# A change to a kernel

A Trainium2 kernel in raw Bass. Each change is traced through the code before it is run; then its result is given, and at the end why.

## The inputs

From the reference program:

~~~python
kernel_name = 'mk_prb_d2_jaxref_r4_28a8d3'
~~~

The reference program's inputs, by name, type and shape:

~~~text
L0_attn_hidden_states: float32 [4, 512, 512]
L0_attn_position_ids: int32 [4, 512]
L0_attn_q_w: float32 [512, 512]
L0_attn_k_w: float32 [512, 512]
L0_attn_v_w: float32 [512, 512]
L0_attn_o_w: float32 [512, 512]
L0_attn_W1: float32 [32, 16, 16]
L0_attn_b1: float32 [32, 1, 16]
L0_attn_ttt_norm_weight: float32 [32, 16]
L0_attn_ttt_norm_bias: float32 [32, 16]
L0_attn_ttt_lr_weight: float32 [32, 1, 512]
L0_attn_ttt_lr_bias: float32 [32, 1]
L0_attn_learnable_token_idx: float32 [16]
L0_attn_post_norm_weight: float32 [512]
L0_attn_post_norm_bias: float32 [512]
L0_ffn_gate_w: float32 [1408, 512]
L0_ffn_up_w: float32 [1408, 512]
L0_ffn_down_w: float32 [512, 1408]
L0_ffn_gate_s: float32 [1408]
L0_ffn_up_s: float32 [1408]
L0_ffn_down_s: float32 [512]
L1_attn_W_DKV: float32 [512, 128]
L1_attn_b_DKV: float32 [128]
L1_attn_W_UK: float32 [128, 2048]
L1_attn_b_UK: float32 [2048]
L1_attn_W_UV: float32 [128, 2048]
L1_attn_b_UV: float32 [2048]
L1_attn_W_DQ: float32 [512, 384]
L1_attn_b_DQ: float32 [384]
L1_attn_W_UQ: float32 [384, 2048]
L1_attn_b_UQ: float32 [2048]
L1_attn_W_QR: float32 [128, 64]
L1_attn_W_KR: float32 [128, 64]
L1_attn_W_O: float32 [2048, 512]
L1_attn_b_O: float32 [512]
L1_ffn_gate_up_proj: float32 [4, 512, 1024]
L1_ffn_down_proj: float32 [4, 512, 512]
~~~

## The kernel

This version passes the check below. Parts that the changes do not touch are left out, as marked.

~~~python
import concourse.bass as bass
from concourse import mybir
from contextlib import ExitStack
import numpy as np
F32 = mybir.dt.float32
F32R = mybir.dt.float32r
ALU = mybir.AluOpType
ACT = mybir.ActivationFunctionType
X_AXIS = mybir.AxisListType.X
P = 128
HID = 512
NF = HID // P
# ... lines 13 to 17 left out
NH, HD, CHUNK = 32, 16, 16
# ... lines 19 to 34 left out
class Chain:
    def __init__(self, eng, sem):
        self.eng, self.sem, self.n = eng, sem, 0
    def link(self, ins):
        self.n += 1
        ins.then_inc(self.sem, 1)
        self.eng.wait_ge(self.sem, self.n)
# ... lines 42 to 47 left out
def build(nc, A, out):
    with ExitStack() as outer:
        def sb_in(stack):
            return lambda name, shape, dt=F32: stack.enter_context(nc.sbuf_tensor(name, shape, dt))
        sem = lambda name: outer.enter_context(nc.semaphore(name))
        banks = [outer.enter_context(nc.psum_tensor(f"bank{i}", [P, TB], F32)) for i in range(8)]
# ... lines 54 to 65 left out
        HX, NX = HID // 2, NH // 2
        scratch = lambda n, shape: nc.dram_tensor(n, shape, F32, kind="Internal").ap()
        cst_dram = scratch("cst_scratch", [NSTEP, BATCH, 2, CHUNK, HX])
        lr_dram = scratch("lr_scratch", [BATCH, NSTEP, CHUNK, 2, NX])
        xs_pc = scratch("xn_pieces", [NTB, P, 2, NF, TB])
        gr_dram = scratch("grad_scratch", [NSUPER, SUPER, 2 * BATCH, HX])
        THIRDS = ((0, 4), (4, 8), (8, 11))
        def ffn_order():
            order = [("gate", 0, 0)]
            for a, (lo, hi) in enumerate(THIRDS):
# ... lines 76 to 79 left out
                order += [("down", a, o) for o in range(NF)]
# ... lines 81 to 83 left out
        width = lambda job: THIRDS[job[1]][1] - THIRDS[job[1]][0] if job[0] == "down" else NF
        fw_pc = scratch("ffn_pieces", [NPC, P, 2, NF, P])
        def raw_piece(job):
            kind, a, i = job
            if kind == "down":
# ... lines 89 to 100 left out
        w2_tile, s_sum = s0("w2_tile", [P, HX]), s0("s_sum", [P, HX])
        w_init = s0("w_init", [P, NF, HD])
        lr = s0("lr", [P, NSTEP, NX])
        ff_sc = s0("ffn_scales", [P, 2, NI])
        hd = lambda ap: ap.rearrange("p (x d) -> p x d", d=HD)
        over_d = lambda ap: ap.unsqueeze(2).broadcast_to([P, NX, HD])
        with ExitStack() as st:
# ... lines 108 to 122 left out
            m16, m4 = s("m16", [P, NX]), s("m4", [P, NF])
            loads = [(ident[:], A["ident"]), (bd16[:], A["bd16"]), (cols[:], A["cols"]), (w_row[:], bcast_rows(A["ttt_w_row"], HID)),
                     (b_row[:], bcast_rows(A["ttt_b_row"], HID)), (lrb[:], bcast_rows(A["lr_b"], NH)), (tokr[:], bcast_rows(A["tok_idx"], CHUNK)),
                     (invp[:], bcast_rows(A["inv_pos"], CHUNK)), (same[:], A["same_chunk"]), (past[:], A["past_chunk"]),
                     (w2_tile[:], A["ttt_w_tile"]), (s_sum[:], A["b1_tile"]), (w_init[:], A["W1_rows"].rearrange("p (g d) -> p g d", g=NF)),
# ... lines 128 to 147 left out
            for i, (kind, k) in enumerate(pieces):
                if kind == "kvw":
                    raws += [(i, fm(A["k_wT_natural"])[:, k, :]), (i, fm(A["v_wT"])[:, k, :])]
                elif kind == "ffn":
# ... lines 152 to 154 left out
            raw_of = [[r for r, (i, _) in enumerate(raws) if i == j] for j in range(len(pieces))]
# ... lines 156 to 166 left out
            ev_count = lambda J: sum(on_act(i) == on_act(J) for i in range(J + 1))
# ... lines 168 to 170 left out
            with nc.Block() as block:
                @block.sync
                def _(sp):
# ... lines 174 to 204 left out
                    def store_cst(t):
                        for m in range(NF):
                            q = NF * t + m
                            sp.wait_ge(cst_done, q + 1)
                            for e in range(2):
                                sp.dma_start(cst_dram[8 * m:8 * m + 8, t, e, :, :],
                                             cs[:, q % NCS, e * HX:(e + 1) * HX]).then_inc(cst_out[q % NCS], 16)
# ... lines 212 to 241 left out
                def _(pool):
# ... lines 243 to 253 left out
                    for t in range(NTB):
# ... lines 255 to 257 left out
                        for m in range(NF):
                            q = NF * t + m
                            pool.wait_ge(ev_dve, ev_count(job_at(t, "V", m)))
                            nc.gpsimd.tensor_tensor(cs[:, q % NCS, :], cs[:, q % NCS, :], w_row[:], ALU.mult).then_inc(cst_done, 1)
# ... lines 262 to 320 left out
                def _(act):
# ... lines 322 to 333 left out
                    def squares(t):
                        for k in range(NF):
# ... lines 336 to 338 left out
                            elif t >= 1:
# ... lines 340 to 387 left out
                    for m in range(NF):
                        q = NF * (NTB - 1) + m
                        act.wait_ge(cst_done, q + 1)
                        for e in range(2):
                            act.dma_start(cst_dram[8 * m:8 * m + 8, NTB - 1, e, :, :],
                                          cs[:, q % NCS, e * HX:(e + 1) * HX]).then_inc(cst_out[q % NCS], 16)
                @block.vector
                def _(dve):
                    ch = Chain(dve, setup)
                    def sum_x(t):
# ... lines 398 to 400 left out
                        for i in range(1, NF):
# ... lines 402 to 405 left out
                            nc.vector.tensor_tensor(x_sum[:], a, x_sb[:, i, :], ALU.add).then_inc(xsum_done, 1)
# ... lines 407 to 414 left out
                    def sum_squares(t):
                        if t >= 1:
                            dve.wait_ge(var_ready, t)
                        for i in range(1, NF):
# ... lines 419 to 422 left out
                            nc.vector.tensor_tensor(v_sum[:], a, sq[:, i % 2, :], ALU.add).then_inc(vsum_done, 1)
                    def normalize(t):
# ... lines 425 to 428 left out
                        for k in range(NF):
                            nc.vector.tensor_tensor(xc[:, k, :], xc[:, k, :], std[:], ALU.mult).then_inc(y_done, 1)
                    def scan_constants():
                        dve.wait_ge(pc_in, 16 * len(loads))
                        ch.link(nc.vector.tensor_tensor(tokr[:], tokr[:], invp[:], ALU.add))
                        ch.link(nc.vector.tensor_scalar_max(tokr[:], tokr[:], 0.0))
                        ch.link(nc.vector.tensor_scalar_mul(ntok15[:], tokr[:, CHUNK - 1:CHUNK], -1.0))
                        ch.link(nc.vector.tensor_tensor(
                            same[:].rearrange("p (c i) -> p c i", i=CHUNK), same[:].rearrange("p (c i) -> p c i", i=CHUNK),
                            tokr[:].unsqueeze(1).broadcast_to([P, P // CHUNK, CHUNK]), ALU.mult))
                        ch.link(nc.vector.tensor_scalar(past[:], past[:], ntok15[:], None, ALU.mult))
                        ch.link(nc.vector.tensor_tensor(t_mask[:], past[:], same[:], ALU.subtract))
                        ch.link(nc.vector.tensor_tensor(w2_tile[:], w2_tile[:], w2_tile[:], ALU.mult))
                        ch.link(nc.vector.tensor_scalar_mul(avg16[:], bd16[:], 1.0 / HD))
                        ch.link(nc.vector.reduce_sum(m4[:], w_init[:], axis=X_AXIS))
                        ch.link(nc.vector.scalar_tensor_tensor(out=w_init[:], in0=m4[:].unsqueeze(2).broadcast_to([P, NF, HD]),
                                                               scalar=-1.0 / HD, in1=w_init[:], op0=ALU.mult, op1=ALU.add))
                        ch.link(nc.vector.reduce_sum(m16[:], hd(s_sum[:]), axis=X_AXIS))
                        ch.link(nc.vector.scalar_tensor_tensor(out=hd(s_sum[:]), in0=over_d(m16[:]), scalar=-1.0 / HD,
                                                               in1=hd(s_sum[:]), op0=ALU.mult, op1=ALU.add))
                    def rates(t):
                        dve.wait_ge(pc_in, 16 * len(loads))
                        dve.wait_ge(lrt_ready, t + 1)
                        nc.vector.tensor_tensor(lr_raw[:, NF * t:NF * t + NF, :], banks[7][:, 0:NF * NH].rearrange("p (m h) -> p m h", h=NH),
                                                lrb[:].unsqueeze(1).broadcast_to([P, NF, NH]), ALU.add).then_inc(lrt_done, 1)
# ... lines 454 to 460 left out
                    for t in range(NTB):
# ... lines 462 to 475 left out
                        for kind in kinds(t)[1:]:
                            for j in range(NF):
# ... lines 478 to 480 left out
                                    nc.vector.tensor_copy(q_t[:, j, t * TB:(t + 1) * TB], banks[J % 4][:]).then_inc(ev_dve, 1)
                                else:
                                    q = NF * t + j
                                    if q >= NCS:
                                        dve.wait_ge(cst_out[q % NCS], 32 * (q // NCS))
                                    nc.vector.tensor_tensor(cs[:, q % NCS, :], b_row[:], banks[J % 4][:], ALU.add).then_inc(ev_dve, 1)
                            if kind == kinds(t)[1] and t + 1 < NTB:
                                normalize(t + 1)
                            if kind == kinds(t)[1] and t == NTB - 1:
                                dve.wait_ge(sig_done, 1)
                                nc.vector.tensor_scalar_mul(lr_raw[:], lr_raw[:], 1.0 / HD).then_inc(sig_done, 1)
                        if t == 0:
                            scan_constants()
        with ExitStack() as st:
            s = sb_in(st)
            NWP, LAG = 5, 9
            xs = s("xs", [P, 2, NF, TB], F32R)
            fw = s("ffn_w", [P, NWP, 2, NF, P], F32R)
            hid_hi, hid_lo = s("hid_hi", [P, 4, TB], F32R), s("hid_lo", [P, 4, TB], F32R)
            silu_g, up_sb, hid, dn_sb = [s(n, [P, 2, TB]) for n in ("silu_g", "up_sb", "hid", "down_sb")]
            acc = s("ff_acc", [P, NF, TB])
            kz = s("kz", [P, 2, NF * BATCH, 2, CHUNK])
            ktz = s("ktz", [P, HID])
            wx = s("w_x", [P, NF * BATCH, NF, HD])
            wc, wsx = s("w_snap", [P, 2, HX]), s("w_snap_x", [P, BATCH, P])
            s_z = s("s_snap", [P, 2, HID])
            cst = s("cst", [P, 2, HX])
            w_sb, t1, t2 = [s(n, [P, HX]) for n in ("w_state", "t1", "t2")]
            sqz = t2
            three = s("gx_gt_xh", [P, 3, HX])
            gx, gt, xh = three[:, 0, :], three[:, 1, :], three[:, 2, :]
            sg, sg_bd, sg_tok = s("sg", [P, 2, HX]), s("sg_bd", [P, BATCH, HX]), s("sg_tok", [P, HX])
            st_v, st_s, st_r, st_f, st_m = [s("st_" + n, [P, NX]) for n in "vsrfm"]
            st3 = s("st_3", [P, 3, NX])
            warm = s("warm", [P, 1])
            st_a, st_b, st_x = st3[:, 0, :], st3[:, 1, :], st3[:, 2, :]
            grad_j = s("grad_j", [P, BATCH, 2, HX])
            grad_bd = s("grad_bd", [P, 2, NF, 2, 2, HD])
            q_bd = s("q_bd", [P, 2, 2, SUPER])
            pt = s("pt", [P, 2, NF, 2, SUPER])
            o_sb, o_sq, o_std = [s(n, [P, TB]) for n in ("o_sb", "o_sq", "o_std")]
            o_y = o_std
            zbank, obank, psp, fb = banks[0], banks[1], banks[2:6], banks[6:8]
            delta = zbank[:, HX:2 * HX]
            names = ("w_done z_ready sq_done var_done std_done sg_done sgbd_dve sgbd_act ssum_done d_done wx_dve wx_act snap_done sz_done wsx_done "
                     "kz_done kt_ready kt_done qbd_done gbd_done p_ready pt_done o_done base_done ocopy_done osq_done ovar_ready ostd_done orec_done "
                     "oxh_done oy_done oq_done chain zero_done f_ready ev_gate ev_up ev_down prod_done hhi_done hlo_done acc_done "
                     "grad_in xs_in acc_in acc_out")
            (w_done, z_ready, sq_done, var_done, std_done, sg_done, sgbd_dve, sgbd_act, ssum_done, d_done, wx_dve, wx_act, snap_done, sz_done, wsx_done,
             kz_done, kt_ready, kt_done, qbd_done, gbd_done, p_ready, pt_done, o_done, base_done, ocopy_done, osq_done, ovar_ready, ostd_done, orec_done,
             oxh_done, oy_done, oq_done, own, zero_done, f_ready, ev_gate, ev_up, ev_down, prod_done, hhi_done, hlo_done, acc_done,
             grad_in, xs_in, acc_in, acc_out) = [sem("ttt_" + x) for x in names.split()]
            wx_zero = sem("ttt_wx_zero")
            cst_in = [sem("ttt_cst_in0"), sem("ttt_cst_in1")]
            grad_out = [sem("ttt_grad_out0"), sem("ttt_grad_out1")]
            fw_in = [sem(f"ttt_fw_in{i}") for i in range(NWP)]
            NPART = NSUPER * NF * BATCH
            NGR = NSUPER * NF
            END = LAG + NPART // 2 + 3
            span = lambda S, b: slice(b * SEQ + S * SUPER, b * SEQ + (S + 1) * SUPER)
            at = lambda p: (p // (NF * BATCH), p // BATCH % NF, p % BATCH)
            parts_at = lambda n: [p for p in (2 * (n - LAG), 2 * (n - LAG) + 1) if 0 <= p < NPART]
            closes_at = lambda n: (n - LAG - 2) // 2 if n >= LAG + 2 and (n - LAG) % 2 == 0 and (n - LAG - 2) // 2 < NGR else None
            finish_at = lambda n: closes_at(n - 1)
            opens_at = lambda n: (n - LAG) // 2 if n >= LAG and (n - LAG) % 2 == 0 and (n - LAG) // 2 < NGR else None
            JOBS = [(t,) + job for t in range(NTB) for job in JOBS_T]
            trips = [width(job) for job in JOBS_T] * NTB
            first = [sum(trips[:j]) for j in range(len(JOBS) + 1)]
            NTRIP = first[-1]
            share = lambda n: (11, 3, 2, 2) if n < LAG else (8, 2, 2, 1) if n < NSTEP else (2, 2, 1, 1)
            bounds = [0]
            for n in range(END):
                for c in share(n):
                    bounds.append(min(NTRIP, bounds[-1] + c))
            assert bounds[-1] == NTRIP
            seg = lambda n, i: (bounds[4 * n + i], bounds[4 * n + i + 1])
            ended = lambda n, i: [j for j in range(len(JOBS)) if seg(n, i)[0] < first[j + 1] <= seg(n, i)[1]]
            kind_of = lambda j: JOBS[j][1]
            nth = lambda j: sum(kind_of(i) == kind_of(j) for i in range(j))
            ev_sem = dict(gate=ev_gate, up=ev_up, down=ev_down)
            DOWN_T = len(THIRDS) * NF
            HALVES = (slice(0, TB // 2), slice(TB // 2, TB))
            with nc.Block() as block:
                @block.sync
                def _(sp):
                    def load_cst(n):
                        if n >= 2:
                            sp.wait_ge(sg_done, n - 1)
                        sp.dma_start(cst[:, n % 2, :], cst_dram[n].rearrange("b e t f -> (b e t) f")).then_inc(cst_in[n % 2], 16)
                    def load_fw(j):
                        if j >= NWP:
                            sp.wait_ge(f_ready, j - NWP + 1)
                        t, kind, a, i = JOBS[j]
                        w = trips[j]
                        sp.dma_start(fw[:, j % NWP, :, 0:w, :].bitcast(F32), fw_pc[j % NPC][:, :, 0:w, :]).then_inc(fw_in[j % NWP], 16)
                    def load_xs(t):
                        if t >= 1:
                            last_up = max(j for j in range(len(JOBS)) if JOBS[j][0] == t - 1 and kind_of(j) == "up")
                            sp.wait_ge(f_ready, last_up + 1)
                        sp.dma_start(xs[:].bitcast(F32), xs_pc[t]).then_inc(xs_in, 16)
                    def load_acc(t):
                        if t >= 1:
                            sp.wait_ge(acc_out, 16 * NF * t)
                        sp.dma_start(acc[:], fm(A["xT"])[:, :, t * TB:(t + 1) * TB]).then_inc(acc_in, 16)
                    load_xs(0)
                    load_fw(0)
# ... lines 587 to 591 left out
                    for n in range(END):
                        for i in range(4):
                            for j in ended(n, i):
                                t, kind, a, o = JOBS[j]
                                if kind == "up" and o == NI - 1 and t + 1 < NTB:
                                    load_xs(t + 1)
                                if j + NWP < len(JOBS):
                                    load_fw(j + NWP)
                                if kind == "down" and a == len(THIRDS) - 1:
# ... lines 601 to 621 left out
                def _(pool):
                    def spread_k(n):
                        if n >= 2:
                            pool.wait_ge(z_ready, n - 1)
                            pool.wait_ge(kt_ready, n - 1)
                        for e in range(2):
                            nc.gpsimd.tensor_scalar(kz[:, n % 2, :, e, :].rearrange("p (g b) t -> p g b t", g=NF),
                                                    k_t[:].rearrange("p g (b l) -> p g b l", b=BATCH)[:, :, :, CHUNK * n:CHUNK * n + CHUNK],
                                                    cols[:, e:e + 1], None, ALU.mult).then_inc(kz_done, 1)
                    def snapshot_s(S):
# ... lines 632 to 635 left out
                        for e in range(2):
                            nc.gpsimd.tensor_scalar(s_z[:, S % 2, :].rearrange("p (x e d) -> p x e d", e=2, d=HD)[:, :, e, :], hd(s_sum[:]),
                                                    cols[:, e:e + 1], None, ALU.mult).then_inc(sz_done, 1)
                    def sum_s(n):
# ... lines 640 to 642 left out
                        nc.gpsimd.tensor_scalar(sg_tok[:], sg[:, n % 2, :], ntok15[:], None, ALU.mult).then_inc(ssum_done, 1)
                        pool.wait_ge(ssum_done, 2 * n + 1)
                        nc.gpsimd.tensor_tensor(s_sum[:], s_sum[:], sg_tok[:], ALU.add).then_inc(ssum_done, 1)
                    def snapshot_w(G):
# ... lines 647 to 650 left out
                        nc.gpsimd.tensor_tensor(
                            wsx[:].rearrange("p b (x d) -> p b x d", d=HD),
                            wc[:, S % 2, g * BATCH * HD:(g + 1) * BATCH * HD].rearrange("p (b d) -> p b d", b=BATCH).unsqueeze(2).broadcast_to([P, BATCH, 8, HD]),
                            bd16[:].rearrange("p (x d) -> p x d", d=HD).unsqueeze(1).broadcast_to([P, BATCH, 8, HD]), ALU.mult).then_inc(wsx_done, 1)
                    def product(q):
# ... lines 656 to 659 left out
                        for h in HALVES:
                            ins = nc.gpsimd.tensor_tensor(hid[:, q % 2, h], up_sb[:, q % 2, h], silu_g[:, q % 2, h], ALU.mult)
                        ins.then_inc(prod_done, 1)
                    def low(q):
                        pool.wait_ge(hhi_done, q + 1)
                        slot = q % NI % 4
                        for h in HALVES:
                            ins = nc.gpsimd.tensor_tensor(hid_lo[:, slot, h], hid[:, q % 2, h], hid_hi[:, slot, h].bitcast(F32), ALU.subtract)
                        ins.then_inc(hlo_done, 1)
                    def add_down(j):
                        t, kind, a, o = JOBS[j]
# ... lines 671 to 676 left out
                        for h in HALVES:
                            ins = nc.gpsimd.tensor_tensor(acc[:, o, h], acc[:, o, h], dn_sb[:, d % 2, h], ALU.add)
                        ins.then_inc(acc_done, 1)
                    def ffn(n, i):
                        for j in ended(n, i):
                            if j >= 1 and kind_of(j - 1) == "up" and kind_of(j) != "down":
                                low(nth(j - 1))
                            if kind_of(j) == "up":
                                product(nth(j))
                                if kind_of(j + 1) == "down":
                                    low(nth(j))
                            if kind_of(j) == "down":
# ... lines 689 to 694 left out
                    for n in range(END):
                        ffn(n, 0)
                        if n < NSTEP:
                            sum_s(n)
                            if n + 2 < NSTEP:
                                spread_k(n + 2)
                            if (n + 1) % STEPS_PER_SUPER == 0 and n + 1 < NSTEP:
                                snapshot_s((n + 1) // STEPS_PER_SUPER)
                        ffn(n, 1)
                        G = opens_at(n + 1)
                        if G is not None:
                            snapshot_w(G)
                        ffn(n, 2)
                        G = finish_at(n)
                        if G is not None:
                            S, g = G // NF, G % NF
                            pool.wait_ge(orec_done, NF * (G + 1))
                            nc.gpsimd.tensor_tensor(o_y[:], o_sb[:], o_std[:], ALU.mult).then_inc(oxh_done, 1)
                        G = finish_at(n - 1)
                        if G is not None:
                            S, g = G // NF, G % NF
                            pool.wait_ge(oy_done, G + 1)
                            dst = q_t[:, g, :].rearrange("p (b l) -> p b l", b=BATCH)[:, :, S * SUPER:(S + 1) * SUPER]
                            nc.gpsimd.tensor_tensor(dst, dst, o_y[:].rearrange("p (b l) -> p b l", b=BATCH), ALU.add).then_inc(oq_done, 1)
                        ffn(n, 3)
                    nc.clear_and_free_semaphores(early_sems)
                @block.tensor
                def _(pe):
                    def ffn(n, i):
                        for x in range(*seg(n, i)):
                            j = max(y for y in range(len(JOBS)) if first[y] <= x)
                            t, kind, a, o = JOBS[j]
                            k, w = x - first[j], trips[j]
                            bank = fb[j % 2]
                            if k == 0:
                                pe.wait_ge(fw_in[j % NWP], 16 * (j // NWP + 1))
                                if j >= 2:
                                    pe.wait_ge(ev_sem[kind_of(j - 2)], nth(j - 2) + 1)
                                if kind == "gate":
                                    pe.wait_ge(xs_in, 16 * (t + 1))
                            if kind == "down" and o == 0:
                                pe.wait_ge(hlo_done, NI * t + THIRDS[a][0] + k + 1)
                            wh, wl = fw[:, j % NWP, 0, k, :], fw[:, j % NWP, 1, k, :]
                            if kind == "down":
                                xh_, xl_ = hid_hi[:, k, :], hid_lo[:, k, :]
                            else:
                                xh_, xl_ = xs[:, 0, k, :], xs[:, 1, k, :]
                            ins = exact_matmul(nc, bank[:], wh, wl, xh_, xl_, start=(k == 0), stop=(k == w - 1))
                            if k == w - 1:
                                ins.then_inc(f_ready, 1)
                    def z_product(n):
                        if n >= 1:
                            pe.wait_ge(ssum_done, 2 * n)
                        pe.wait_ge(wx_dve, 2 * (n + 1))
                        pe.wait_ge(wx_act, 2 * (n + 1))
                        pe.wait_ge(kz_done, 2 * (n + 1))
                        nc.tensor.matmul(zbank[:, 0:HX], bd16[:], s_sum[:], start=True, stop=False, skip_group_check=True)
                        for g in range(NF):
                            for b in range(BATCH):
                                ins = nc.tensor.matmul(zbank[32 * b:32 * b + 32, g * NF * HD:(g + 1) * NF * HD],
                                                       kz[:, n % 2, g * BATCH + b, :, :].rearrange("p e t -> p (e t)"),
                                                       wx[:, g * BATCH + b, :, :].rearrange("p x d -> p (x d)"),
                                                       start=False, stop=(g == NF - 1), skip_group_check=True)
                        ins.then_inc(z_ready, 1)
                    def state_update(n):
                        pe.wait_ge(sgbd_dve, 2 * (n + 1))
                        pe.wait_ge(sgbd_act, 2 * (n + 1))
                        pe.wait_ge(kt_done, n + 1)
                        for g in range(NF):
                            for x in range(NF):
                                c = (g * NF + x) * HD
                                ins = nc.tensor.matmul(delta[32 * x:32 * x + 32, g * BATCH * HD:(g + 1) * BATCH * HD],
                                                       ktz[:, g * P + 32 * x:g * P + 32 * x + 32], sg_bd[:, :, c:c + HD],
# ... lines 768 to 849 left out
                def _(act):
                    def expand(n):
                        act.wait_ge(w_done, n + 1)
                        if n == 0:
                            act.wait_ge(wx_zero, 1)
                        for x in (2, 3):
                            r = slice(32 * x, 32 * x + 32)
                            nc.scalar.activation(wx[r, :, x, :], hd(w_sb[r, :]), ACT.Copy).then_inc(wx_act, 1)
# ... lines 858 to 873 left out
                    def spread_grad(p):
# ... lines 875 to 880 left out
                        for e in range(2):
                            nc.scalar.activation(grad_bd[:, p % 2, :, e, e, :], hd(grad_j[:, b, e, g * NF * HD:(g + 1) * NF * HD]), ACT.Copy)\
                                .then_inc(gbd_done, 1)
                    def high(j):
                        q = nth(j)
                        act.wait_ge(prod_done, q + 1)
                        downs = [y for y in range(j) if kind_of(y) == "down"]
# ... lines 888 to 890 left out
                    def ffn(n, i):
                        for j in ended(n, i):
                            t, kind, a, o = JOBS[j]
                            x, bank = nth(j), fb[j % 2]
                            if j >= 1 and kind_of(j - 1) == "up" and kind != "down":
# ... lines 896 to 901 left out
                            elif kind == "up":
# ... lines 903 to 905 left out
                                if kind_of(j + 1) == "down":
# ... lines 907 to 922 left out
                    for n in range(END):
                        ps = parts_at(n)
                        if n < NSTEP:
                            nc.scalar.activation(warm[:], eps[:, 0:1], ACT.Sqrt)
                            act.wait_ge(z_ready, n + 1)
                            nc.scalar.activation(sqz[:], zbank[:, 0:HX], ACT.Square).then_inc(sq_done, 1)
                            act.wait_ge(var_done, n + 1)
                            nc.scalar.activation(st_s[:], st_v[:], ACT.Sqrt, bias=eps[:, 1:2], scale=1.0 / HD).then_inc(std_done, 1)
# ... lines 931 to 969 left out
                def _(dve):
                    ch = Chain(dve, own)
                    def expand(n):
                        if n >= 1:
                            dve.wait_ge(d_done, n)
                            dve.wait_ge(wx_act, 2 * n)
                            if (n - 1) % STEPS_PER_SUPER == 0:
                                dve.wait_ge(snap_done, (n - 1) // STEPS_PER_SUPER + 1)
                            nc.vector.tensor_tensor(w_sb[:], w_sb[:], delta, ALU.add).then_inc(w_done, 1)
                        if n == 0:
                            dve.wait_ge(wx_zero, 1)
                        dve.wait_ge(w_done, n + 1)
                        for x in (0, 1):
                            r = slice(32 * x, 32 * x + 32)
                            nc.vector.tensor_copy(wx[r, :, x, :], hd(w_sb[r, :])).then_inc(wx_dve, 1)
                    def factors(p, tiles):
                        dve.wait_ge(p_ready, p + 1)
                        if p >= 2:
                            dve.wait_ge(o_done, p - 1)
                        for i in tiles:
                            nc.vector.scalar_tensor_tensor(
                                out=pt[:, p % 2, i, :, :], in0=psp[i][:, 0:2 * SUPER].rearrange("p (h t) -> p h t", h=2), scalar=1.0,
                                in1=t_mask[:].unsqueeze(1).broadcast_to([P, 2, SUPER]), op0=ALU.add, op1=ALU.mult).then_inc(pt_done, 1)
                    nc.vector.memset(wx[:], 0.0).then_inc(wx_zero, 1)
                    nc.vector.tensor_copy(w_sb[:].rearrange("p (g b d) -> p g b d", g=NF, b=BATCH),
                                          w_init[:].unsqueeze(2).broadcast_to([P, NF, BATCH, HD])).then_inc(w_done, 1)
                    expand(0)
                    for n in range(END):
                        ps = parts_at(n)
                        if n < NSTEP:
                            dve.wait_ge(sq_done, n + 1)
                            nc.vector.reduce_sum(st_v[:], hd(sqz[:]), axis=X_AXIS).then_inc(var_done, 1)
                            dve.wait_ge(std_done, n + 1)
                            ch.link(nc.vector.reciprocal(st_r[:], st_s[:]))
                            ch.link(nc.vector.tensor_tensor(hd(xh), hd(zbank[:, 0:HX]), over_d(st_r[:]), ALU.mult))
                            ch.link(nc.vector.tensor_tensor(gt, xh, w2_tile[:], ALU.mult))
                            dve.wait_ge(cst_in[n % 2], 16 * (n // 2 + 1))
                            ch.link(nc.vector.tensor_tensor(gt, gt, cst[:, n % 2, :], ALU.add))
                            ch.link(nc.vector.tensor_tensor(gx, gt, xh, ALU.mult))
                            ch.link(nc.vector.reduce_sum(st3[:].rearrange("p a x -> p (a x)"), three[:].rearrange("p a (x d) -> p (a x) d", d=HD), axis=X_AXIS))
                            ch.link(nc.vector.scalar_tensor_tensor(out=st_m[:], in0=st_a, scalar=-1.0 / HD, in1=st_x, op0=ALU.mult, op1=ALU.mult))
                            ch.link(nc.vector.tensor_tensor(st_b, st_b, st_m[:], ALU.add))
                            ch.link(nc.vector.scalar_tensor_tensor(out=hd(t1[:]), in0=over_d(st_a), scalar=-1.0 / HD, in1=hd(xh),
                                                                   op0=ALU.mult, op1=ALU.mult))
                            ch.link(nc.vector.scalar_tensor_tensor(out=hd(t2[:]), in0=over_d(st_b), scalar=-1.0 / HD, in1=hd(gt),
                                                                   op0=ALU.mult, op1=ALU.add))
                            ch.link(nc.vector.tensor_tensor(st_f[:], st_r[:], lr[:, n, :], ALU.mult))
                            ch.link(nc.vector.tensor_tensor(t1[:], t1[:], t2[:], ALU.add))
                            if n >= 2:
                                dve.wait_ge(grad_out[n % 2], 16 * (n // 2))
                                dve.wait_ge(ssum_done, 2 * (n - 1))
                            nc.vector.tensor_tensor(hd(sg[:, n % 2, :]), hd(t1[:]), over_d(st_f[:]), ALU.mult).then_inc(sg_done, 1)
                            dve.wait_ge(sg_done, n + 1)
                            if n == 0:
                                dve.wait_ge(zero_done, 2)
                            for b in (0, 1):
                                r = slice(32 * b, 32 * b + 32)
                                nc.vector.tensor_copy(sg_bd[r, b, :], sg[r, n % 2, :]).then_inc(sgbd_dve, 1)
                        if ps:
                            factors(ps[0], (0, 1))
                        if n + 1 < NSTEP:
                            expand(n + 1)
                        if ps:
                            factors(ps[0], (2, 3))
                        G = finish_at(n)
                        if G is not None:
                            dve.wait_ge(ostd_done, G + 1)
                            for c in range(NF):
                                nc.vector.reciprocal(o_std[:, c * P:(c + 1) * P], o_std[:, c * P:(c + 1) * P]).then_inc(orec_done, 1)
                        if ps:
                            factors(ps[1], range(NF))
        L0c.close()
# ... lines 1042 to 1055 left out
        qk = [place(f"qk{i}", [P, 2, 2, 3, SEQ], F32R, at) for i, at in enumerate((96, 0))]
# ... lines 1057 to 1062 left out
        ctx = [place(f"ctx{i}", [P, 2, NBLK, SEQ], F32R, at) for i, at in enumerate((160, 184))]
        xg = [place(f"xg{i}", [P, NF // 2, SEQ], F32, at) for i, at in enumerate((124, 200))]
        nmax, rsum = place("nmax", [P, 2 * HG], F32, 204), place("rsum", [P, 2 * HG], F32, 204.0625)
        (wk_in, wq_in, ckv_in, cq_in, uvo_in, const_in, xg_in, y_out, pj_ready, rot_done, roped_done, rope_hi, rope_lo, nhi_done, nlo_done,
         s_ready, max_done, exp_done, sum_done, norm_done, t_ready, tev_hi, tev_lo, pv_ready, c_hi_done, c_lo_done, out_ready, out_done) = [
            sem("att_" + x) for x in (
                "wk_in wq_in ckv_in cq_in uvo_in const_in xg_in y_out pj_ready rot_done roped_done rope_hi rope_lo nhi_done nlo_done "
                "s_ready max_done exp_done sum_done norm_done t_ready tev_hi tev_lo pv_ready c_hi_done c_lo_done out_ready out_done").split()]
        tok_in = [sem("att_tok_in0"), sem("att_tok_in1")]
        uvo_end_in = sem("att_uvo_end_in")
        NG = BATCH * NHG
        NQD = NBLK * NG
        KINDS = [(kq, part) for kq in (1, 0) for part in range(4)]
        JOBS = len(KINDS)
# ... lines 1077 to 1079 left out
        def att_jobs(n):
            p, G = (n + 1) % 4, (n + 1) // 4
            slots = [[], [], [], []]
            if n < 3:
                early = {-1: (0, 1, 2, 3), 0: (4, 5), 1: (6,), 2: (7,)}[n]
                slots[0] += [("ctx", n - 1, 0)] if n >= 1 else []
                for x, j in enumerate(early):
# ... lines 1087 to 1102 left out
        order_of = {job: J for J, job in enumerate(ORDER)}
# ... lines 1104 to 1126 left out
        def rotary(dve, G, j):
            kq, part = KINDS[j]
            dve.wait_ge(pj_ready, JOBS * G + j + 1)
# ... lines 1130 to 1132 left out
            nc.vector.scalar_tensor_tensor(out=rot[:, part, :], in0=job_bank(("proj", G, j))[:], scalar=rope_b[:, kq, part, G % NHG:G % NHG + 1],
                                           in1=cosin[:, part, :], op0=ALU.add, op1=ALU.mult).then_inc(rot_done, 1)
# ... lines 1135 to 1149 left out
        def rest_high(act, G, j):
            kq, part = KINDS[j]
            c = 2 * (G % NHG) + part - 2
            act.wait_ge(pj_ready, JOBS * G + j + 1)
# ... lines 1154 to 1157 left out
        def rest_low(dve, G, j):
# ... lines 1159 to 1161 left out
            nc.vector.scalar_tensor_tensor(out=qk[G % 2][:, 1, kq, part - 1, :], in0=job_bank(("proj", G, j))[:], scalar=nope_b[:, kq, c:c + 1],
                                           in1=qk[G % 2][:, 0, kq, part - 1, :].bitcast(F32), op0=ALU.add, op1=ALU.subtract).then_inc(nlo_done, 1)
# ... lines 1164 to 1167 left out
        with ExitStack() as st:
# ... lines 1169 to 1193 left out
            two = lambda n: [sem("post_" + n), sem("ln1_" + n)]
            tok_ready, bn_done, mv_done, dev_done, rec_done, nmr_done, y_done, feat_ready, yhi_done, ylo_done = [two(n) for n in (
                "tok_ready", "bn_done", "mv_done", "dev_done", "rec_done", "nmr_done", "y_done", "feat_ready", "yhi_done", "ylo_done")]
            (ow_in, xf_in, lw_in, sm_in, owhi_done, owlo_done, lwhi_done, lwlo_done, cst_done, c_ready, c_done, o_ready, x1_done,
             pc_ready, hi_done, lo_done, ckvf_done, gw1_in, gw2_in, bacc_done, e_ready, whi_done, wlo_done, es_done, eh_done, hhi_done, hlo_done, eo_done) = [
                sem("mid_" + x) for x in (
                    "ow_in xf_in lw_in sm_in owhi_done owlo_done lwhi_done lwlo_done cst_done c_ready c_done o_ready x1_done "
                    "pc_ready hi_done lo_done ckvf_done gw1_in gw2_in bacc_done e_ready whi_done wlo_done es_done eh_done hhi_done hlo_done eo_done").split()]
            xf_in = [sem(f"mid_xf_in{t}") for t in range(NTB)]
            pc_out = [sem(f"mid_piece_out{i}") for i in range(NSLOT)]
            raw_in = [sem(f"mid_raw_in{i}") for i in range(NRAWE)]
            xg_out = [sem("mid_xg_out0"), sem("mid_xg_out1")]
# ... lines 1206 to 1215 left out
            upto = lambda n: sum(halves[:n + 1])
# ... lines 1217 to 1220 left out
            ejobs = [(kind, e, i) for e in range(NEXP) for kind, i in
                     [(kind, i) for i in range(NEI) for kind in ("gate", "up")] + [("down", o) for o in range(NF)]]
# ... lines 1223 to 1225 left out
            TAIL = [("down", 0), ("down", 1), ("proj", 0), ("proj", 1), ("proj", 2), ("proj", 3), ("down", 2), ("proj", 4), ("proj", 5),
                    ("down", 3), ("proj", 6), ("proj", 7)]
# ... lines 1228 to 1234 left out
            with nc.Block() as block:
                @block.sync
                def _(sp):
                    def load_raw(r):
# ... lines 1239 to 1245 left out
                        src = fm(A["dnp"][e])[:, :, i * P:(i + 1) * P] if kind == "down" else \
# ... lines 1247 to 1292 left out
                    for r, (kind, e, i) in enumerate(ejobs[:TAIL_AT]):
# ... lines 1294 to 1306 left out
                        if kind == "down":
# ... lines 1308 to 1310 left out
                    for kind, i in TAIL:
                        if kind == "down":
                            store_xg(NF * (NEXP - 1) + i)
                        elif i == NF - 1:
# ... lines 1315 to 1321 left out
                def _(pool):
                    pool.wait_ge(ow_in, 16)
                    for k in range(NF):
                        nc.gpsimd.tensor_scalar(ow_hi[:, k, :], ow_raw[:, k, :], small[:, SM["post_w"] + k:SM["post_w"] + k + 1], None, ALU.mult)\
# ... lines 1326 to 1338 left out
                def _(pe):
# ... lines 1340 to 1384 left out
                    def piece(n):
# ... lines 1386 to 1398 left out
                        elif kind == "tok":
# ... lines 1400 to 1402 left out
                        elif kind == "uvo":
# ... lines 1404 to 1428 left out
                    def expert_job(r):
# ... lines 1430 to 1437 left out
                        elif kind == "up":
# ... lines 1439 to 1448 left out
                        for k in range(NF):
                            if kind == "down":
                                if i == 0:
                                    pe.wait_ge(hlo_done, NEI * e + k + 1)
                                xh, xl = hid_hi[:, k, :], hid_lo[:, k, :]
                            else:
                                xh, xl = of_expert(xn_hi[:, k, :], e), of_expert(xn_lo[:, k, :], e)
                            ins = exact_matmul(nc, bank[:], ring[:, r % NRING, 0, k, :], ring[:, r % NRING, 1, k, :], xh, xl,
# ... lines 1457 to 1478 left out
                    for r, (kind, e, i) in enumerate(ejobs[:TAIL_AT]):
# ... lines 1480 to 1482 left out
                    for kind, i in TAIL:
                        if kind == "down":
# ... lines 1485 to 1495 left out
                def _(act):
# ... lines 1497 to 1526 left out
                    def piece_high(n):
# ... lines 1528 to 1540 left out
                        elif kind == "cq":
                            nc.scalar.activation(hi, bank[:], ACT.Identity, bias=b_lat[:, 1 + m:2 + m]).then_inc(hi_done, 1)
                        elif kind in ("tok", "uvo"):
# ... lines 1544 to 1585 left out
                    for r, (kind, e, i) in enumerate(ejobs[:TAIL_AT]):
# ... lines 1587 to 1610 left out
                def _(dve):
# ... lines 1612 to 1616 left out
                    def scales(z, b):
# ... lines 1618 to 1621 left out
                        nc.vector.scalar_tensor_tensor(out=nmr[:, z, b:b + 1], in0=mv[:, z, b, 0:1], scalar=-1.0, in1=rec[:, z, b:b + 1],
                                                       op0=ALU.mult, op1=ALU.mult).then_inc(nmr_done[z], 1)
# ... lines 1624 to 1631 left out
                    def piece_low(n):
# ... lines 1633 to 1639 left out
                        elif kind == "cq":
                            nc.vector.scalar_tensor_tensor(out=lo, in0=bank[:], scalar=b_lat[:, 1 + m:2 + m], in1=hi,
                                                           op0=ALU.add, op1=ALU.subtract).then_inc(lo_done, 1)
                        elif kind in ("tok", "uvo"):
                            nc.vector.tensor_tensor(lo, bank[:], hi, ALU.subtract).then_inc(lo_done, 1)
                        else:
                            by = SCALE if kind == "wq" else 1.0
                            nc.vector.scalar_tensor_tensor(out=lo[:, 0:HG * RD], in0=bank[:, 0:HG * RD], scalar=by,
                                                           in1=hi[:, 0:HG * RD], op0=ALU.mult, op1=ALU.subtract).then_inc(lo_done, 1)
                            nc.vector.scalar_tensor_tensor(out=lo[:, HG * RD:], in0=g_wkn[:, 0, :] if kind == "wk" else g_wqn[:, t, :], scalar=by,
                                                           in1=hi[:, HG * RD:], op0=ALU.mult, op1=ALU.subtract).then_inc(lo_done, 1)
                    def bias_sum(h):
                        if h % HG == 0:
                            dve.wait_ge(gw1_in, 32 * (h // HG + 1))
                        if h == 0:
                            nc.vector.tensor_scalar(b_acc, g_wo[:, 0, :], b_uv[:, 0:1], None, ALU.mult).then_inc(bacc_done, 1)
                        else:
                            dve.wait_ge(bacc_done, h)
                            nc.vector.scalar_tensor_tensor(out=b_acc, in0=g_wo[:, h % HG, :], scalar=b_uv[:, h:h + 1], in1=b_acc,
                                                           op0=ALU.mult, op1=ALU.add).then_inc(bacc_done, 1)
                    nc.vector.memset(zero[:], 0.0).then_inc(cst_done, 1)
                    nc.vector.memset(one[:], 1.0).then_inc(cst_done, 1)
                    def ow_low(k):
                        dve.wait_ge(owhi_done, k + 1)
                        nc.vector.scalar_tensor_tensor(out=ow_lo[:, k, :], in0=ow_raw[:, k, :], scalar=small[:, SM["post_w"] + k:SM["post_w"] + k + 1],
                                                       in1=ow_hi[:, k, :].bitcast(F32), op0=ALU.mult, op1=ALU.subtract).then_inc(owlo_done, 1)
                    sums(0, 0)
                    for j in range(S0, SE):
# ... lines 1668 to 1690 left out
                        if 0 <= j < NO:
# ... lines 1692 to 1697 left out
                            nc.vector.scalar_tensor_tensor(out=x1[:, o, blk(t)], in0=banks[4 + j % 2][:], scalar=c_out[:, o:o + 1], in1=x1[:, o, blk(t)],
                                                           op0=ALU.add, op1=ALU.add).then_inc(x1_done, 1)
# ... lines 1700 to 1711 left out
                    def add_residual(e, i):
# ... lines 1713 to 1716 left out
                        nc.vector.tensor_tensor(e_out[:, q % 2, :].rearrange("p (b j) -> p b j", b=BATCH),
                                                x1[:, i, :].rearrange("p (b j e) -> p e b j", b=BATCH, e=NEXP)[:, e, :, :],
                                                banks[4 + q % 2][:].rearrange("p (b j) -> p b j", b=BATCH), ALU.add).then_inc(eo_done, 1)
                    for r, (kind, e, i) in enumerate(ejobs[:TAIL_AT]):
                        n = NEI * e + i
                        if kind == "up":
# ... lines 1723 to 1727 left out
                            nc.vector.tensor_tensor(e_hid[:, n % 2, :], e_silu[:, n % 2, :], banks[2 + n % 2][:], ALU.mult).then_inc(eh_done, 1)
# ... lines 1729 to 1734 left out
                        if kind == "down":
                            add_residual(e, i)
                    for kind, i in TAIL:
                        if kind == "down":
                            add_residual(NEXP - 1, i)
                            if i == 0:
                                dve.wait_ge(c_ready, 2)
                                nc.vector.tensor_tensor(bo[:], bo[:], banks[6][:, 0:NF], ALU.add).then_inc(c_done, 1)
                                nc.vector.tensor_scalar(rope_b[:, 0, :, :].rearrange("p b g -> p (b g)"), banks[7][:, 0:2 * NHG], SCALE, None, ALU.mult).then_inc(c_done, 1)
                                nc.vector.tensor_copy(rope_b[:, 1, :, :].rearrange("p b g -> p (b g)"), banks[7][:, 2 * NHG:4 * NHG]).then_inc(c_done, 1)
                                nc.vector.tensor_scalar(nope_b[:, 0, :], nope_b[:, 0, :], SCALE, None, ALU.mult).then_inc(c_done, 1)
                                dve.wait_ge(c_done, 5)
                        elif i % 4 < 2:
# ... lines 1748 to 1751 left out
        with nc.Block() as block:
            @block.sync
            def _(sp):
                def load_k(G):
                    sp.wait_ge(pj_ready, JOBS * (G - 1) + 4)
# ... lines 1757 to 1759 left out
                def load_q(G):
                    sp.wait_ge(pj_ready, JOBS * G)
# ... lines 1762 to 1772 left out
                def load_uvo_end():
                    sp.wait_ge(pj_ready, JOBS * NG)
# ... lines 1775 to 1808 left out
            def _(pool):
                def norm(u):
                    pool.wait_ge(sum_done, u + 1)
                    nc.gpsimd.tensor_scalar(probs[:, u % 8, :], probs[:, u % 8, :], rsum[:, u % 8:u % 8 + 1], None, ALU.mult).then_inc(norm_done, 1)
# ... lines 1813 to 1822 left out
            def _(pe):
# ... lines 1824 to 1873 left out
                for n in range(-1, LAST + 1):
                    if n + 1 < NQD:
                        scores(n + 1)
                    for hh, slot in enumerate(att_jobs(n)):
                        if 0 <= n < NQD:
                            turn(HG * n + hh)
                        for job in slot:
# ... lines 1881 to 1886 left out
                            elif kind == "proj":
# ... lines 1888 to 1891 left out
            def _(act):
# ... lines 1893 to 1911 left out
                for n in range(-1, LAST + 1):
                    p, G = (n + 1) % 4, (n + 1) // 4
                    for hh, slot in enumerate(att_jobs(n)):
# ... lines 1915 to 1927 left out
            def _(dve):
                def maximum(u):
# ... lines 1930 to 1932 left out
                    nc.vector.tensor_reduce(nmax[:, u % 8:u % 8 + 1], banks[u % HG][:], axis=X_AXIS, op=ALU.max, negate=True).then_inc(max_done, 1)
# ... lines 1934 to 1947 left out
                def accumulate(G, o):
                    dve.wait_ge(out_ready, NF * G + o + 1)
                    bank = job_bank(("out", G, o))
                    if G % NHG == 0:
                        dve.wait_ge(xg_in, 32 * (G // NHG + 1))
                        nc.vector.scalar_tensor_tensor(out=xg[o // 2][:, o % 2, :], in0=bank[:], scalar=bo[:, o:o + 1], in1=xg[o // 2][:, o % 2, :],
                                                       op0=ALU.add, op1=ALU.add).then_inc(out_done, 1)
                    else:
                        dve.wait_ge(out_done, NF * (G - 1) + o + 1)
                        nc.vector.tensor_tensor(xg[o // 2][:, o % 2, :], xg[o // 2][:, o % 2, :], bank[:], ALU.add).then_inc(out_done, 1)
                for n in range(-1, LAST + 1):
                    for hh, slot in enumerate(att_jobs(n)):
# ... lines 1960 to 1967 left out
                        for kind, a, j in slot:
                            if kind == "ctx":
                                context_low(a)
                            elif kind == "out":
                                accumulate(a, j)
                            elif j % 4 < 2:
# ... lines 1974 to 1976 left out
def shape_constants():
    r, c = np.arange(P)[:, None], np.arange(P)[None, :]
    f = lambda a: np.ascontiguousarray(a, dtype=np.float32)
    cst = {
        "ident": f(r == c),
        "bd16": f(r // HD == c // HD),
# ... lines 1983 to 1994 left out
def layouts(inp):
# ... lines 1996 to 1998 left out
    rho = np.arange(NH * HD).reshape(2, NF, 4, HD).transpose(1, 2, 0, 3).reshape(-1)
# ... lines 2000 to 2005 left out
    L = {
# ... lines 2007 to 2014 left out
        "W1_rows": np.ascontiguousarray(a["L0_attn_W1"].reshape(2, NF, 4, HD, HD).transpose(2, 0, 3, 1, 4)).reshape(P, NF * HD), "b1_tile": first_row,
# ... lines 2016 to 2041 left out
~~~

## The check

Each version is built for the chip and then run in the instruction-level simulator with its race detector on. The run must end, and the outputs must be finite and agree with the reference within bounds. A version can fail by a data race, a semaphore race, a deadlock, NaN or inf, wrong values, a read of memory that it has not written, or a refusal by the build. The simulator fills memory that was never written with NaN and refuses most reads of bytes that still belong to an earlier tile.

## Change 1, to the kernel above

~~~diff
--- before.py
+++ after.py
@@ -507,13 +507,13 @@
             cst = s("cst", [P, 2, HX])
             w_sb, t1, t2 = [s(n, [P, HX]) for n in ("w_state", "t1", "t2")]
             sqz = t2
-            three = s("gx_gt_xh", [P, 3, HX])
-            gx, gt, xh = three[:, 0, :], three[:, 1, :], three[:, 2, :]
+            two_g, xh = s("gx_gt", [P, 2, HX]), s("xh", [P, HX])
+            gx, gt = two_g[:, 0, :], two_g[:, 1, :]
             sg, sg_bd, sg_tok = s("sg", [P, 2, HX]), s("sg_bd", [P, BATCH, HX]), s("sg_tok", [P, HX])
             st_v, st_s, st_r, st_f, st_m = [s("st_" + n, [P, NX]) for n in "vsrfm"]
-            st3 = s("st_3", [P, 3, NX])
+            st2 = s("st_2", [P, 2, NX])
             warm = s("warm", [P, 1])
-            st_a, st_b, st_x = st3[:, 0, :], st3[:, 1, :], st3[:, 2, :]
+            st_a, st_b = st2[:, 0, :], st2[:, 1, :]
             grad_j = s("grad_j", [P, BATCH, 2, HX])
             grad_bd = s("grad_bd", [P, 2, NF, 2, 2, HD])
             q_bd = s("q_bd", [P, 2, 2, SUPER])
@@ -530,7 +530,7 @@
              kz_done, kt_ready, kt_done, qbd_done, gbd_done, p_ready, pt_done, o_done, base_done, ocopy_done, osq_done, ovar_ready, ostd_done, orec_done,
              oxh_done, oy_done, oq_done, own, zero_done, f_ready, ev_gate, ev_up, ev_down, prod_done, hhi_done, hlo_done, acc_done,
              grad_in, xs_in, acc_in, acc_out) = [sem("ttt_" + x) for x in names.split()]
-            wx_zero = sem("ttt_wx_zero")
+            wx_zero, mean_done = sem("ttt_wx_zero"), sem("ttt_mean_done")
             cst_in = [sem("ttt_cst_in0"), sem("ttt_cst_in1")]
             grad_out = [sem("ttt_grad_out0"), sem("ttt_grad_out1")]
             fw_in = [sem(f"ttt_fw_in{i}") for i in range(NWP)]
@@ -997,19 +997,22 @@
                     for n in range(END):
                         ps = parts_at(n)
                         if n < NSTEP:
+                            dve.wait_ge(z_ready, n + 1)
+                            nc.vector.reduce_sum(st_m[:], hd(zbank[:, 0:HX]), axis=X_AXIS).then_inc(mean_done, 1)
                             dve.wait_ge(sq_done, n + 1)
                             nc.vector.reduce_sum(st_v[:], hd(sqz[:]), axis=X_AXIS).then_inc(var_done, 1)
+                            dve.wait_ge(mean_done, n + 1)
+                            ch.link(nc.vector.scalar_tensor_tensor(out=hd(zbank[:, 0:HX]), in0=over_d(st_m[:]), scalar=-1.0 / HD, in1=hd(zbank[:, 0:HX]),
+                                                                   op0=ALU.mult, op1=ALU.add))
                             dve.wait_ge(std_done, n + 1)
                             ch.link(nc.vector.reciprocal(st_r[:], st_s[:]))
-                            ch.link(nc.vector.tensor_tensor(hd(xh), hd(zbank[:, 0:HX]), over_d(st_r[:]), ALU.mult))
-                            ch.link(nc.vector.tensor_tensor(gt, xh, w2_tile[:], ALU.mult))
+                            ch.link(nc.vector.tensor_tensor(hd(xh[:]), hd(zbank[:, 0:HX]), over_d(st_r[:]), ALU.mult))
+                            ch.link(nc.vector.tensor_tensor(gt, xh[:], w2_tile[:], ALU.mult))
                             dve.wait_ge(cst_in[n % 2], 16 * (n // 2 + 1))
                             ch.link(nc.vector.tensor_tensor(gt, gt, cst[:, n % 2, :], ALU.add))
-                            ch.link(nc.vector.tensor_tensor(gx, gt, xh, ALU.mult))
-                            ch.link(nc.vector.reduce_sum(st3[:].rearrange("p a x -> p (a x)"), three[:].rearrange("p a (x d) -> p (a x) d", d=HD), axis=X_AXIS))
-                            ch.link(nc.vector.scalar_tensor_tensor(out=st_m[:], in0=st_a, scalar=-1.0 / HD, in1=st_x, op0=ALU.mult, op1=ALU.mult))
-                            ch.link(nc.vector.tensor_tensor(st_b, st_b, st_m[:], ALU.add))
-                            ch.link(nc.vector.scalar_tensor_tensor(out=hd(t1[:]), in0=over_d(st_a), scalar=-1.0 / HD, in1=hd(xh),
+                            ch.link(nc.vector.tensor_tensor(gx, gt, xh[:], ALU.mult))
+                            ch.link(nc.vector.reduce_sum(st2[:].rearrange("p a x -> p (a x)"), two_g[:].rearrange("p a (x d) -> p (a x) d", d=HD), axis=X_AXIS))
+                            ch.link(nc.vector.scalar_tensor_tensor(out=hd(t1[:]), in0=over_d(st_a), scalar=-1.0 / HD, in1=hd(xh[:]),
                                                                    op0=ALU.mult, op1=ALU.mult))
                             ch.link(nc.vector.scalar_tensor_tensor(out=hd(t2[:]), in0=over_d(st_b), scalar=-1.0 / HD, in1=hd(gt),
                                                                    op0=ALU.mult, op1=ALU.add))
~~~

### Trace

**Step 1. Hunks in order.**
- Hunk 1 splits `three` ([P, 3, HX]) into `two_g` ([P, 2, HX]) and a separate `xh` ([P, HX]). It shrinks `st3` to `st2` and drops `st_x`.
- Hunk 2 adds the semaphore `mean_done`.
- Hunk 3, in the vector step loop, adds a `reduce_sum` of `zbank[:, 0:HX]` into `st_m` after `z_ready`. It adds an in-place `scalar_tensor_tensor` on `zbank[:, 0:HX]` and rewrites the `xh` operands. It narrows the joint reduction to two planes and removes the `st_m`/`st_b` correction.

**Step 2. Space and names.** HX is 256. Per partition, `three` took 3072 bytes, and `two_g` plus `xh` take 2048 + 1024. `st3` took 192 bytes and `st2` takes 128. There is no growth. `gx` and `gt` remain slices. `xh` is now a tensor, and each printed use reads `xh[:]`. The FFN uses `xh_`, a different name. Uses in left-out lines cannot be seen. The names `st_x` and `three` have no printed use left.

**Step 3. Who writes the reduction input.** `two_g` plane 1 is `gt`, written by the product and then by the `cst` add. Plane 0 is `gx`, written by `gt * xh`. Both are linked through `ch` before the reduction. The input view is [P, 32, 16] and the output view is [P, 32], so plane 0 gives `st_a` = sum of gx and plane 1 gives `st_b` = sum of gt. Were these roles the same before? Yes: plane 0 was `gx` and plane 1 was `gt`. No byte is read unwritten.

**Step 4. Does dropping the correction change values?** The old code computed `st_m = -st_a * st_x / HD` and added it to `st_b`, which has a term only where `xh` has a nonzero sum. The new code makes `zbank = z - sum(z)/HD` before scaling, so sum(xh) is zero up to rounding and the removed term vanishes. Is the variance still right? `sqz` is the square of the uncentred z, but `scan_constants` centres `w_init` and `s_sum` along d. The gradient terms use `-sum/HD` corrections, so the updates keep the mean near zero. E[z²] therefore equals the variance within rounding. The arithmetic agrees with the former result.

**Step 5. Legality.** The first new instruction reads fp32 PSUM into SBUF. The second has `in0` = broadcast `st_m` in SBUF and `in1` = PSUM, with fp32 PSUM as output. The Trainium skill's PSUM page allows one tensor input from PSUM and 4-byte writes, and both hold. The view `hd(zbank[:, 0:HX])` has shape [P, 16, 16], matching `over_d`.

**Step 6. Same-engine dependencies.** At n=0, the mean reduction increments `mean_done` to 1. The `st_v` reduction follows, then `wait_ge(mean_done, 1)` precedes the read of `st_m`. At n=5 the value is 6, and at the last step it is NSTEP. Only this instruction increments it. The old `st_m` reader was linked, and the new reader is linked too, so the next trip's overwrite is ordered. The in-place result is linked before the `xh` product reads it.

**Step 7. In-place write against the Scalar read.** The Scalar engine issues `activation(sqz[:], zbank[:, 0:HX], ACT.Square).then_inc(sq_done, 1)`. The vector queue passes `wait_ge(sq_done, n + 1)` before it issues the centring write, so the read at n has completed. That pair is ordered.

**Step 8. In-place write against TensorE.** `state_update(n)` writes `delta`, the other half of bank 0, and waits on `sgbd_dve` of `2 * (n + 1)`. Those increments come after the linked centring. `z_product(n+1)` needs `wx_dve` of 2(n+2), which comes from `expand(n+1)`, later in the vector program. Its first matmul has `start=True`, so centred values are not accumulated upon. VectorE writes leave the written bits alone. This pair closes as well.

**Step 9. The new mean read against the Scalar read.** Both engines wait for the same event: vector has `dve.wait_ge(z_ready, n + 1)` then `reduce_sum(st_m[:], hd(zbank[:, 0:HX]))`, and scalar has `act.wait_ge(z_ready, n + 1)` then `Square` of the same columns. Does anything order them? At n=0, `z_ready` = 1 releases both. The vector wait on `sq_done` stands after the mean read, and scalar's wait on `var_done` stands after Square. Scalar does not wait on `mean_done` anywhere printed. At n=5 `z_ready` = 6 releases both again, and the last trip is the same. The accesses cover all 128 partitions of `banks[0]`, so all four quadrants.

Before the change, the vector engine's first read of z followed `sq_done`. The removed order is exactly what kept the two engines apart. The Trainium skill's PSUM page says two different engines on one bank and quadrant raise `PSUM_COLLISION`. It includes ScalarE read against VectorE read and reports wrong data from colliding readers. No byte is written by either, so an ordinary write-based race does not exist, but a bank conflict does.

**Step 10. Do earlier neighbours shift the reads apart?** Before the scalar wait there is a `warm` Sqrt, and before the vector wait at n=0 there is `expand(0)`, on which `z_ready` depends through `wx_dve`. Both engines can be parked at `z_ready` when it rises. FFN work on scalar may delay it on some trips, but nothing enforces that delay. The overlap is possible on every trip and likely on the first.

**Step 11. Cycles and semaphores.** `z_ready` (n+1) depends on `expand(n)`, which precedes the new wait in program order, so no cycle forms. `z_ready` has a single incrementer. `mean_done` adds one semaphore. The total cannot be formed because lines are left out, though the printed groups leave room.

**Step 12. Weighing.** Values, space, operands and same-engine waits all hold. The remaining finding is the unordered pair of reads on bank 0 by ScalarE and VectorE, released together by `z_ready`. Whether the check treats two reads as a bank conflict is the uncertainty; if it does not, the version should pass. The forecast is a PSUM bank conflict at the first steps, with a substantial chance of a pass.

Verdict before the run: it fails with a data race (chance of passing: 46 in 100).

### Result

The version failed with a data race.

~~~text
PsumBankConflict: PSUM bank conflict (core 0): Activation READ(bank0) and the earlier DVE READ(bank0) both use PSUM bank 0, partitions 0-31, and nothing orders them: the earlier instruction is DVE instruction #133 and engine Activation is only synchronized with DVE instructions through #132.
Prior Instruction I-9586 : DVE TensorReduce wait:S[ttt_z_ready]>=1 out=[dt.float32@st_m_set:[[16, 128], [1, 16]]] in=[dt.float32@bank0_set:[[512, 128], [16, 16], [1, 16]]] op=AluOpType.add axis=AxisListType.X  update:S[ttt_mean_done]++1
Current Instruction I-7999 : ACT Activation wait:S[ttt_z_ready]>=1 out=[dt.float32@t2_set:[[256, 128], [1, 256]]] in=[dt.float32@bank0_set:[[512, 128], [1, 256]], 0, 1, 0] func=ActivationFunctionType.Square  update:S[ttt_sq_done]++1
  F
~~~

## Trying a fix

Step 9 found this fault. DVE instruction #133, waiting for `ttt_z_ready` at 1, is the new mean reduction; the Activation is `Square` at the same count. The message places the pair on bank 0, partitions 0-31, with Activation synchronized only through #132. The mean read needs `sq_done` first.

~~~diff
--- before.py
+++ after.py
@@ -998,7 +998,6 @@
                         ps = parts_at(n)
                         if n < NSTEP:
-                            dve.wait_ge(z_ready, n + 1)
+                            dve.wait_ge(sq_done, n + 1)
                             nc.vector.reduce_sum(st_m[:], hd(zbank[:, 0:HX]), axis=X_AXIS).then_inc(mean_done, 1)
-                            dve.wait_ge(sq_done, n + 1)
                             nc.vector.reduce_sum(st_v[:], hd(sqz[:]), axis=X_AXIS).then_inc(var_done, 1)
                             dve.wait_ge(mean_done, n + 1)
~~~

`Square` waits for `z_ready` and increments `sq_done` on completion, so the moved wait puts the mean read after both the matmuls and the Scalar read. No cycle forms, because `Square` waits for nothing from this trip's reductions. Counts and space stay as they are. The remaining risks are a left-out access to bank 0 or a left-out user of the removed names, and rounding from the centring; all look small. Chance of passing: 88 in 100.

The patched version passed the check.

The pass confirms that `sq_done` before the mean read closes the conflict, and that the centring and dropped correction keep the outputs within bounds; the patched version was not run on a chip. The patch cures the fault. It gives up only the mean read's chance to start before `Square` has finished; the rest of the change stays. No other printed place needs mending, and the left-out lines that the forecast left open brought no fault.

## Why change 1 failed

The Trainium skill's PSUM page decides the case: two different engines need an order between them for one bank and quadrant, reads against reads included. In the first kernel the vector engine's first read of z came after `sq_done` and `std_done`, so `Square` had finished.

A chip would be harmed where the reads overlap: the page measures a ScalarE read with a VectorE read as a collision, with wrong data in the readers.

The trace in hindsight. The forecast of a bank conflict was right, though at 46 in 100 it was close to even. Step 9 decided it. The doubt of step 12, whether the check counts two reads as a bank conflict, is settled: it does. Step 2 (other uses of the renamed buffers) and step 11 (the semaphore total) rested on left-out lines; the patched version keeps both the renaming and `mean_done`, and it built and passed. The algebra of step 4, that the removed correction vanishes after centring, is now borne out to an output within the bounds, since the patched version keeps the centring.

To carry over. When a PSUM access is added or moved ahead of a wait on another engine, check whether that wait was also what kept the two engines off one bank and quadrant. A shared start semaphore releases both and orders neither.
